# A change to a kernel

A Trainium2 kernel in raw Bass. Each change is traced through the code before it is run; then its result is given, and at the end why.

## The inputs

From the reference program:

~~~python
kernel_name = 'mk_gps_d1_gnn_r8_93bc4c'
~~~

The reference program's inputs, by name, type and shape:

~~~text
x: float32 [6250, 256]
src: int32 [106250]
dst: int32 [106250]
edge_weight: float32 [106250]
edge_weight_n2: float32 [106250]
L0_gnn_weight_low: float32 [256, 256]
L0_gnn_weight_high: float32 [256, 256]
L0_gnn_weight_mlp: float32 [256, 256]
L0_gnn_att_vec_low: float32 [256, 1]
L0_gnn_att_vec_high: float32 [256, 1]
L0_gnn_att_vec_mlp: float32 [256, 1]
L0_gnn_att_vec: float32 [3, 3]
L0_mix_w_qkv: float32 [256, 768]
L0_mix_b_qkv: float32 [768]
L0_mix_kln_g: float32 [32]
L0_mix_kln_b: float32 [32]
L0_mix_vln_g: float32 [32]
L0_mix_vln_b: float32 [32]
L0_mix_w1: float32 [256, 256]
L0_mix_b1: float32 [256]
L0_mix_w2: float32 [256, 256]
L0_mix_b2: float32 [256]
L0_ffn_attention_mask: float32 [8, 1, 1, 512]
L0_ffn_wr: float32 [256, 1]
L0_ffn_br: float32 [1]
L0_ffn_w1: float32 [256, 1024]
L0_ffn_b1: float32 [1024]
L0_ffn_w2: float32 [1024, 256]
L0_ffn_b2: float32 [256]
~~~

## The kernel

This version passes the check below. Parts that the changes do not touch are left out, as marked.

~~~python
from contextlib import ExitStack
import concourse.bass as bass
from concourse import mybir
F32 = mybir.dt.float32
F16 = mybir.dt.float16
I32 = mybir.dt.int32
U16 = mybir.dt.uint16
BF16 = mybir.dt.bfloat16
ALU = mybir.AluOpType
ACT = mybir.ActivationFunctionType
# ... lines 11 to 17 stand in the diff
GS = 10
# ... lines 19 to 26 stand in the diff
    return bass.ds(start, size)
def wait(eng, sem, value):
    if isinstance(value, int) and value <= 0:
        return
    eng.wait_ge(sem, value)
def build(nc, a, out):
    N, D = a["x"].shape
    E = a["src"].shape[0]
    HID = a["L0_ffn_w1"].shape[1]
    T = -(-N // P)
    TAIL = N - (T - 1) * P
    NB = 2 * T
    KD = D // P
    KF = HID // P
    HEADS, HC = 8, 32
    G = -(-E // (P * BB))
# ... lines 43 to 46 left out
    UNITS = GC // 2
    STEPS = PR * UNITS
    CAP = 2 * STEPS
    CHUNKS = G * STEPS
# ... lines 51 to 58 stand in the diff
    EARLY = 3
    Q = T // 2
    NW = 27
    FOUR = 4
    NQ = -(-T // FOUR)
# ... lines 64 to 70 stand in the diff
        sems = {}
        def S(name):
            if name not in sems:
                sems[name] = ctx.enter_context(nc.semaphore(name))
            return sems[name]
# ... lines 76 to 78 left out
        arena_a = sb("arena", [P, AW])
        def place_at(at, shape, dt=F32):
            n = 1
            for m in shape[1:]:
                n *= m
            width = n if dt in (F32, I32) else -(-n // 2)
            assert at + width <= AW, (at, shape)
            flat = arena_a[0:shape[0], at:at + width]
            if dt != F32:
                flat = flat.bitcast(dt)
            if len(shape) == 2:
                return flat
            names = "abcd"[:len(shape) - 1]
            return flat.rearrange(f"p ({' '.join(names)}) -> p {' '.join(names)}", **dict(zip(names, shape[1:])))
        class Region:
            def __init__(self, at):
                self.at = at
            def take(self, shape, dt=F32):
                t = place_at(self.at, shape, dt)
                n = 1
                for m in shape[1:]:
                    n *= m
                self.at += n if dt in (F32, I32) else -(-n // 2)
                return t
        base = sb("base", [P, T * D])
        side = sb("side", [P, T * D])
# ... lines 105 to 107 left out
        MIXED = r1.at
# ... lines 109 to 119 left out
        SORTED = r1.at
        oh = r1.take([P, BB, NB], BF16)
        prod = r1.take([P, BB, NB + GS], F16)
# ... lines 123 to 126 left out
        diag = r1.take([P, NB])
        rankf = r1.take([P, GROUPS * NB], F16)
        stage_rec = r1.take([P, 2, GC * 4])
        iota_q = r1.take([P, STEPS], U16)
        r2 = Region(MIXED)
        w1f = r2.take([P, KD, HID])
        w2f = r2.take([P, KF, D])
        wlow = r2.take([P, KD, D])
        whigh = r2.take([P, KD, D])
        att_rows = r2.take([P, 2, D])
# ... lines 137 to 144 stand in the diff
        cand = r2.take([P, 15])
        cnt = r2.take([P, 15])
        thr = r2.take([P, 2, 5])
# ... lines 148 to 159 stand in the diff
        def lead_take(where, shape, dt=F32):
            n = 1
            for m in shape[1:]:
                n *= m
            width = n if dt in (F32, I32) else -(-n // 2)
            at = lead[where]
            lead[where] = at + width
            assert lead[where] <= T * D
            flat = (base if where == "base" else side)[0:shape[0], at:at + width]
            if dt != F32:
                flat = flat.bitcast(dt)
            if len(shape) == 2:
                return flat
            names = "abcd"[:len(shape) - 1]
            return flat.rearrange(f"p ({' '.join(names)}) -> p {' '.join(names)}", **dict(zip(names, shape[1:])))
        digit = lead_take("base", [P, 3, SLOTS], I32)
        h12 = lead_take("base", [P, 2, SLOTS], BF16)
        oh2 = lead_take("base", [P, SLOTS * H2], BF16)
        oh1 = lead_take("side", [P, SLOTS * H1], BF16)
        grid = lead_take("base", [P, H1, HG], I32)
        grid_eq = lead_take("base", [P, H1, HG])
        jmask = lead_take("base", [P, HG])
        hmask = lead_take("base", [P, H1])
        spread = lead_take("base", [P, H2, H1, H2])
        hsel = lead_take("base", [P, G * H2, HG])
        hcnt = lead_take("base", [P, G, H2])
        cnt_i = lead_take("base", [P, G], I32)
        cnt_b = lead_take("base", [P, G], I32)
# ... lines 188 to 196 left out
        ddi = lead_take("base", [P, G], I32)
        dlo = lead_take("base", [P, G], I32)
        pclip = lead_take("side", [1, NR])
        pint = lead_take("side", [1, NR], I32)
        ptab = lead_take("side", [1, NR], I32)
        pparts = lead_take("side", [1, 3, T], I32)
        halfdiff = lead_take("side", [P, P])
        wqkv = lead_take("side", [P, KD, 3 * D])
        bqkv = lead_take("side", [P, 3 * D])
        wkv = lead_take("side", [P, KD, 2 * D])
        wq = lead_take("side", [P, KD, D])
        bkv = lead_take("side", [P, 2 * D])
        bkv3 = lead_take("side", [P, 2 * D], BF16)
        row32 = lead_take("side", [P, P], I32)
# ... lines 211 to 220 left out
        before = sb("before", [P, P], BF16)
# ... lines 222 to 239 left out
        packed = sb("packed", [1, T], I32)
# ... lines 241 to 265 left out
        here_nodes = sb("here_nodes", [P, 2, BK])
        sg = sb("sg", [P, 8, 3])
        nr = sb("nr", [P, 8])
        nri = sb("nri", [P, 2], I32)
# ... lines 270 to 276 left out
        bank = [ctx.enter_context(nc.psum_tensor(f"bank{i}", [P, 512], F32)) for i in range(8)]
        psT = bank[2].rearrange("p (k u n) -> p k u n", k=KD, u=2)
        KVB = (3, 4, 6, 7)
        RANKS = GROUPS * NB
        DEST = 320
        block = ctx.enter_context(nc.Block())
        def schedule(eng, slot):
            for n in range(2):
                slot(n, n, n, n + 1, n - 1, None, None)
            with eng.Fori(1, 5) as it:
                for par in range(2):
                    n = 2 * it + par
                    slot(n, par, n, n + 1, n - 1, None, None)
            for n in range(10, MIX + 2):
                slot(n, n % 2, n if n < NQ else None, n + 1 if n + 1 < NQ else None, n - 1 if n - 1 < NQ else None,
                     n - MIX if n >= MIX else None, n - MIX - 1 if n > MIX else None)
            with eng.Fori(8, 12) as it:
                for par in range(2):
                    n = 2 * it + par
                    slot(n, par, None, None, None, n - MIX, n - MIX - 1)
            for n in range(24, G):
                slot(n, n % 2, None, None, None, n - MIX if n - MIX < NQ else None, n - MIX - 1)
        def tiles_of(a):
# ... lines 300 to 319 stand in the diff
            stage(2, True, True, True, False)
            with eng.Fori(3, T) as i:
                stage(i, True, True, True, True)
# ... lines 323 to 327 left out
        def quad_rows(dram, a):
            v = dram[ds(a * FOUR * P, FOUR * P), :] if not isinstance(a, int) else dram[a * FOUR * P:(a + 1) * FOUR * P, :]
# ... lines 330 to 334 left out
        def _(sp):
            sp.wait_ge(S("raw_padded"), 3)
            for k, name in ((0, "src"), (3, "dst"), (1, "edge_weight"), (2, "edge_weight_n2")):
                v = a[name]
                dst = raw[:, k, :].bitcast(I32) if k in (0, 3) else raw[:, k, :]
                sem = S("src_loaded") if k == 0 else S("raw_loaded")
                with nc.allow_non_contiguous_dma(reason="the few edges beyond whole columns"):
# ... lines 342 to 344 left out
            sp.dma_start(bqkv[:, :], a["L0_mix_b_qkv"].rearrange("(o n) -> o n", o=1).to_broadcast([P, 3 * D])).then_inc(S("qkv_loaded"), 16)
            def load_x(a, par):
                wait(sp, S("xn_ready"), a - 1)
                sp.sem_inc(S("sp_tick"), 1)
# ... lines 349 to 353 left out
            def store_xn(a):
                sp.wait_ge(S("xn_ready"), a + 1)
                sp.sem_inc(S("sp_tick"), 1)
# ... lines 357 to 362 left out
            cols = dict(reason="biases by partition")
            sp.dma_start(att_mlp[:, :], a["L0_gnn_att_vec_mlp"].rearrange("d o -> o d").to_broadcast([P, D])).then_inc(S("w_loaded"), 16)
            sp.dma_start(br[:, :], a["L0_ffn_br"].rearrange("(o n) -> o n", o=1).to_broadcast([P, 1])).then_inc(S("w_loaded"), 16)
            sp.dma_start(att9[:, :], a["L0_gnn_att_vec"].rearrange("(o a) b -> o (a b)", o=1).to_broadcast([P, 9])).then_inc(S("w_loaded"), 16)
            for r, t in ((a["L0_mix_vln_g"], gam_v), (a["L0_mix_vln_b"], bet_v)):
                sp.dma_start(t[:, :], r.rearrange("(o n) -> o n", o=1).to_broadcast([P, HC])).then_inc(S("w_loaded"), 16)
            with nc.allow_non_contiguous_dma(**cols):
# ... lines 370 to 381 left out
            sp.dma_start(b2m[:, :], a["L0_mix_b2"].rearrange("(o n) -> o n", o=1).to_broadcast([P, D])).then_inc(S("w_loaded"), 16)
# ... lines 383 to 385 left out
            with sp.Fori(1, 5) as it:
                for par in range(2):
                    store_xn(2 * it + par)
                    load_x(2 * it + par + 2, par)
# ... lines 390 to 395 left out
            def load_mix(a, par):
                wait(sp, S("l3_ready"), a - 1)
                sp.sem_inc(S("sp_tick"), 1)
                one = tiles_of(a) == 1
                if one:
# ... lines 401 to 404 left out
                sp.sem_inc(S("sp_tick"), 1)
                wait(sp, S("mxt_done"), 2 * a)
                sp.sem_inc(S("sp_tick"), 1)
                if one:
# ... lines 409 to 413 left out
            with sp.Fori(1, 6) as it:
                for par in range(2):
                    load_mix(2 * it + par, par)
# ... lines 417 to 421 left out
            sp.dma_start(x1[:, :], a["L0_ffn_b2"].rearrange("(o n) -> o n", o=1).to_broadcast([P, D])).then_inc(S("b2f_loaded"), 16)
            for k, name in enumerate(("L0_gnn_att_vec_low", "L0_gnn_att_vec_high")):
                sp.dma_start(att_rows[:, k, :], a[name].rearrange("d o -> o d").to_broadcast([P, D])).then_inc(S("rows_loaded"), 16)
            sp.dma_start(wr[:, :], a["L0_ffn_wr"].rearrange("d o -> o d").to_broadcast([P, D])).then_inc(S("rows_loaded"), 16)
# ... lines 426 to 444 stand in the diff
            relay(0, 0)
            relay(0, 1)
            with sp.Fori(1, COLS // RR) as kk:
                relay(kk, 0)
                relay(kk, 1)
            for u in range(-(-(COLS % RR) // GR)):
                relay(COLS // RR, u, min(GR, COLS % RR - u * GR))
# ... lines 452 to 460 left out
        def _(pool):
            def const(ins):
                ins.then_inc(S("const"), 1)
            pool.memset(raw[:, 0, :].bitcast(I32)[:, FULL:SLOTS], NB * BK).then_inc(S("raw_padded"), 1)
            pool.memset(raw[:, 3, :].bitcast(I32)[:, FULL:SLOTS], 0).then_inc(S("raw_padded"), 1)
            pool.memset(raw[:, 1:3, FULL:SLOTS], 0.0).then_inc(S("raw_padded"), 1)
            const(pool.iota(grid[:, :, :], pattern=[[HG, H1], [1, HG]], base=0, channel_multiplier=-1))
# ... lines 468 to 491 left out
            def scatter(g, par):
                pool.wait_ge(S("rec_staged"), g + 1)
                pool.sem_inc(S("pool_tick"), 1)
                pool.wait_ge(S("idx_ready"), g + 1)
                pool.sem_inc(S("pool_tick"), 1)
                for u in range(UNITS):
                    pool.indirect_dma_start(
                        rec_dram, bass.IndirectOffsetOnAxis(ap=idx[0:PR, par, u:u + 1], axis=0),
                        stage_rec[0:PR, par, u * 8:(u + 1) * 8], None).then_inc(S(f"scattered{par}"), 16)
            with pool.Fori(0, G // 2) as it:
                scatter(2 * it, 0)
                scatter(2 * it + 1, 1)
            pool.wait_ge(S("xn_stored"), 16 * NQ)
            pool.wait_ge(S("mix_read"), NQ)
            pool.wait_ge(S("l3_ready"), NQ)
            def gather(kk, columns=RR):
                for v in range(columns):
# ... lines 509 to 521 stand in the diff
            gather(COLS // RR, COLS % RR)
            pool.wait_ge(S("w_ready"), T)
            pool.affine_select(out=wkey[:, T - 1:T], in_=wall[:, T - 1:T], compare_op=ALU.is_ge, fill=SENTINEL,
                               base=TAIL - 1, pattern=[[0, 1]], channel_multiplier=-1).then_inc(S("w_masked"), 1)
        @block.vector
        def _(dve):
            chain = [0]
            def step(ins, do_wait=True):
                chain[0] += 1
                ins.then_inc(S("dve_step"), 1)
                if do_wait:
                    dve.wait_ge(S("dve_step"), chain[0])
            dve.wait_ge(S("raw_padded"), 3)
            dve.wait_ge(S("src_loaded"), 16 * 2)
            src_i = raw[:, 0, :].bitcast(I32)
            step(dve.tensor_scalar(digit[:, 0, :], src_i, 6, None, ALU.logical_shift_right), False)
            step(dve.tensor_scalar(digit[:, 1, :], src_i, 9, None, ALU.logical_shift_right), False)
            step(dve.tensor_scalar(digit[:, 2, :], src_i, 6, H2 - 1, ALU.logical_shift_right, ALU.bitwise_and))
            step(dve.tensor_copy(h12[:, 0, :], digit[:, 1, :]), False)
            step(dve.tensor_copy(h12[:, 1, :], digit[:, 2, :]))
            for k, (o, w) in enumerate(((oh1, H1), (oh2, H2))):
# ... lines 543 to 552 left out
            for k in range(H2):
                w = H1 if k < NB - (H1 - 1) * H2 else H1 - 1
                step(dve.tensor_copy(spread[:, k, 0:w, k], hmask[:, 0:w]), False)
            step(dve.tensor_scalar(neg98[:, :], ident[:, NB:NB + 1], -1.0, None, ALU.mult), False)
            step(dve.tensor_copy(iota32[:, :], row32[:, :]), False)
            step(dve.tensor_copy(bkt[:, :], digit[:, 0, :]))
            step(dve.tensor_tensor(earlier[:, :, :], iota_b[:, 0:GS].unsqueeze(2).to_broadcast([P, GS, GS]),
                                   iota_b[:, 0:GS].unsqueeze(1).to_broadcast([P, GS, GS]), ALU.is_gt), False)
            step(dve.tensor_scalar(nbase[:, :], ramp[:, 0:NB], float(BK), None, ALU.mult), False)
            step(dve.tensor_copy(io64[:, :], ramp[:, 0:BK]), False)
            dve.wait_ge(S("raw_loaded"), 16 * 6)
            step(dve.tensor_copy(raw[:, 0, :], src_i), False)
            step(dve.tensor_copy(raw[:, 3, :], raw[:, 3, :].bitcast(I32)))
            step(dve.scalar_tensor_tensor(raw[:, 0, FULL:SLOTS], bkt[:, FULL:SLOTS], float(NB), raw[:, 0, FULL:SLOTS],
                                          ALU.is_lt, ALU.mult), False)
            M = H1 * HG
            PER = 10
            dve.wait_ge(S("hist_done"), 1)
            for n in range(0, G, PER):
                w = min(PER, G - n) * H2
                step(dve.tensor_tensor(hsel[0:M, n * H2:n * H2 + w, :],
                                       bank[2 + n // PER][0:M, 0:w * HG].rearrange("p (b j) -> p b j", j=HG),
                                       jmask[0:M, :].unsqueeze(1).to_broadcast([M, w, HG]), ALU.mult))
# ... lines 576 to 591 left out
            dve.wait_ge(S("gstart_ready"), 1)
            step(dve.tensor_copy(gstart[0:NR, :], bank[6][0:NR, 64:65]))
            dve.scalar_tensor_tensor(delta[0:NR, :], excl[0:NR, :], gstart[0:NR, 0:1], lposs[0:NR, :],
                                     ALU.add, ALU.subtract).then_inc(S("delta_ready"), 1)
# ... lines 596 to 605 stand in the diff
            step(dve.tensor_copy(ddi[0:NR, :], bank[7][0:NR, 0:G]))
            step(dve.tensor_scalar(dlo[0:NR, :], ddi[0:NR, :], 255, None, ALU.bitwise_and))
            step(dve.tensor_tensor(dig[0:NR, :, 0], ddi[0:NR, :], dlo[0:NR, :], ALU.subtract), False)
            step(dve.tensor_copy(dig[0:NR, :, 1], dlo[0:NR, :]))
# ... lines 610 to 612 left out
            def one_hot(g):
                dve.tensor_scalar(diag[0:NB, :], ident[0:NB, 0:NB], lpo[0:NB, ds(g, 1)], None, ALU.mult)
                for s in range(GROUPS):
                    ins = dve.tensor_tensor(oh[:, s * GS:(s + 1) * GS, :], bkt[:, ds(g * BB + s * GS, GS)].unsqueeze(2).to_broadcast([P, GS, NB]),
                                            iota_b[:, 0:NB].unsqueeze(1).to_broadcast([P, GS, NB]), ALU.is_equal)
                ins.then_inc(S("oh_ready"), 1)
            def find_ties(g):
                b = bkt3[:, ds(g * GROUPS, GROUPS), :]
                dve.tensor_tensor(same4, b.unsqueeze(3).to_broadcast([P, GROUPS, GS, GS]),
                                  b.unsqueeze(2).to_broadcast([P, GROUPS, GS, GS]), ALU.is_equal).then_inc(S("same_set"), 1)
                dve.wait_ge(S("same_set"), g + 1)
                dve.tensor_tensor(prod4[:, :, :, NB:NB + GS], same4, earlier[:, :, :].unsqueeze(1).to_broadcast([P, GROUPS, GS, GS]),
                                  ALU.mult).then_inc(S("ties_set"), 1)
            def pick_rank(g):
                dve.wait_ge(S("rank_copied"), g + 1)
                dve.tensor_tensor(prod4[:, :, :, 0:NB], oh[:, :, :].rearrange("p (s j) b -> p s j b", s=GROUPS),
                                  rankf[:, :].rearrange("p (s b) -> p s b", s=GROUPS).unsqueeze(2).to_broadcast([P, GROUPS, GS, NB]),
                                  ALU.mult).then_inc(S("prod_set"), 1)
            def place(g, par):
                dve.wait_ge(S("prod_set"), g + 1)
                dve.wait_ge(S("ties_set"), g + 1)
                with nc.allow_low_precision(reason="whole numbers below 2 ** 13"):
# ... lines 635 to 638 left out
                if not (isinstance(g, int) and g < 2):
                    dve.wait_ge(S("quot_ready"), GROUPS * g - GROUPS)
                dve.tensor_tensor(p32[:, par, :], posi[:, :], gci[:, :], ALU.subtract).then_inc(S("pos_ready"), 1)
            def cells(g):
                dve.tensor_tensor(cell[:, :, :], gci[:, :].unsqueeze(2).to_broadcast([P, BB, GC]),
                                  ramp[:, 0:GC].unsqueeze(1).to_broadcast([P, BB, GC]), ALU.is_equal).then_inc(S("cell_hot"), 1)
            def cell_records(g):
                dve.wait_ge(S("cell_hot"), g + 1)
                wait(dve, S("quot_used"), GROUPS * g)
                for s in range(GROUPS):
                    t = slice(s * GS, (s + 1) * GS)
                    dve.tensor_tensor(cellrec[:, t, :].rearrange("p t (f c) -> p t f c", f=4),
                                      cell[:, t, :].unsqueeze(2).to_broadcast([P, GS, 4, GC]),
                                      raw[:, :, ds(g * BB + s * GS, GS)].rearrange("p f t -> p t f").unsqueeze(3).to_broadcast([P, GS, 4, GC]),
                                      ALU.mult).then_inc(S("cellrec_ready"), 1)
            def step_mask(g):
                wait(dve, S("dest_done"), g)
                dve.tensor_scalar(steps[0:NT, :], iota_q[0:NT, :], lq[0:NT, ds(g, 1)], None, ALU.is_ge).then_inc(S("steps_set"), 1)
            def destinations(g, par):
                dve.wait_ge(S("dest_done"), g + 1)
                if not (isinstance(g, int) and g < 2):
# ... lines 660 to 693 left out
            def ln_moments(a, par):
# ... lines 695 to 699 left out
                dve.sem_inc(S("dve_tick"), 1)
# ... lines 701 to 738 left out
            def mix_out(a, par):
# ... lines 740 to 749 left out
                dve.tensor_tensor(xl[:, par, 0:m, :], side[:, ds(FOUR * a * D, m * D)].rearrange("p (t d) -> p t d", d=D),
                                  att_mlp[:, :].unsqueeze(1).to_broadcast([P, m, D]), ALU.mult).then_inc(S("l3_prod"), 1)
                dve.wait_ge(S("l3_prod"), a + 1)
                dve.tensor_reduce(l3[:, ds(FOUR * a, m)], xl[:, par, 0:m, :], AX.X, ALU.add).then_inc(S("l3_ready"), 1)
            def slot(g, par, kv, ln, post, mix, mixed):
                more = not (isinstance(g, int) and g == G - 1)
# ... lines 756 to 776 left out
                if isinstance(g, int) and g == NQ:
                    fold_w1()
                if more:
# ... lines 780 to 782 left out
                if more:
                    find_ties(g + 1)
                step_mask(g)
            def fold_kv():
# ... lines 787 to 795 left out
                gv = gam_v[:, :].unsqueeze(1).to_broadcast([P, nh, HC])
                bv1 = bet_v[:, :].unsqueeze(1).to_broadcast([P, P // HC, HC])
# ... lines 798 to 800 left out
                step(dve.tensor_scalar(kv_row[:, KD:2 * KD], bet_k[:, 0:1].to_broadcast([P, KD]), float(N), None, ALU.mult))
# ... lines 802 to 827 left out
            ln_moments(0, 0)
            ln_apply(0, 0)
            schedule(dve, slot)
# ... lines 831 to 858 stand in the diff
                    ins.then_inc(S("pa"), 1)
                    dve.wait_ge(S("pa"), n0 + k)
                dve.tensor_copy(lg[:, 2:3], l3[:, ds(i, 1)])
# ... lines 862 to 867 left out
                nxt(dve.scalar_tensor_tensor(att_prod[:, :, :], sg[:, 0, :].unsqueeze(1).to_broadcast([P, 3, 3]), 1.0, att_neg[:, :, :],
# ... lines 869 to 879 left out
                nxt(dve.scalar_tensor_tensor(x1[:, :], lh[:, 0:D], sg[:, 1, 0:1], base[:, ds(i * D, D)], ALU.mult, ALU.add), 8)
                dve.scalar_tensor_tensor(ybuf[:, :], lh[:, D:2 * D], sg[:, 1, 1:2], x1[:, :], ALU.mult, ALU.add).then_inc(S("lh_used"), 1)
                dve.wait_ge(S("lh_used"), i + 1)
                nxt(dve.scalar_tensor_tensor(x1[:, :], side[:, ds(i * D, D)], sg[:, 1, 2:3], ybuf[:, :], ALU.mult, ALU.add), 9)
                nxt(dve.bn_stats(st6[:, :], x1[:, :]), 10)
                dve.sem_inc(S("dve_tick"), 1)
# ... lines 886 to 888 left out
                nxt(dve.tensor_scalar(nri[:, 0:1], nr[:, 0:1].bitcast(I32), 1, None, ALU.logical_shift_right), 13)
                dve.tensor_scalar(nri[:, 1:2], nri[:, 0:1], -1.0, float(0x5F3759DF), ALU.mult, ALU.add).then_inc(S("x1_guess"), 1)
            def post_b(i):
# ... lines 892 to 895 left out
                dve.tensor_tensor(base[:, ds(i * D, D)], x1[:, :], x2n[:, :], ALU.add)
                dve.tensor_tensor_reduce(out=ybuf[:, :], in0=x2n[:, :], in1=wr[:, :], scale=1.0, scalar=0.0,
                                         op0=ALU.mult, op1=ALU.add, accum_out=nr[:, 5:6]).then_inc(S("w_sum"), 1)
                dve.wait_ge(S("w_sum"), i + 1)
                dve.tensor_scalar(wall[:, ds(i, 1)], nr[:, 5:6], br[:, 0:1], None, ALU.add).then_inc(S("w_ready"), 1)
                dve.wait_ge(S("w_ready"), i + 1)
# ... lines 902 to 922 stand in the diff
            wb = wkey[:, :].bitcast(I32)
            step(dve.tensor_scalar(keyi[:, 0, :], wb, 31, -2147483648, ALU.arith_shift_right, ALU.bitwise_or))
            step(dve.tensor_tensor(keyi[:, 1, :], wb, keyi[:, 0, :], ALU.bitwise_xor))
            step(dve.tensor_scalar(keyi[:, 2, :], keyi[:, 1, :], 16, None, ALU.logical_shift_right), False)
# ... lines 927 to 932 left out
            for part in range(2):
                key = keyf[:, 0 if part == 0 else 2, :]
                for r in range(4):
                    unit = float(16 ** (3 - r))
                    step(dve.tensor_scalar(cand[:, :], iota15[:, :], unit, thr[:, part, r:r + 1], ALU.mult, ALU.add))
                    step(dve.tensor_tensor(cmpb[:, :, :], key.unsqueeze(1).to_broadcast([P, 15, T]),
                                           cand[:, :].unsqueeze(2).to_broadcast([P, 15, T]), ALU.is_ge))
                    dve.tensor_reduce(cnt[:, :], cmpb[:, :, :], AX.X, ALU.add).then_inc(S("cnt_ready"), 1)
# ... lines 941 to 944 left out
                    step(dve.tensor_scalar(thr[:, part, r + 1:r + 2], kc[:, 15:16], unit, thr[:, part, r:r + 1], ALU.mult, ALU.add))
                if part == 0:
# ... lines 947 to 968 left out
            with dve.Fori(0, T) as i:
                dve.scalar_tensor_tensor(base[:, ds(i * D, D)], side[:, ds(i * D, D)], mask[:, ds(i, 1)],
                                         base[:, ds(i * D, D)], ALU.mult, ALU.add).then_inc(S("out_ready"), 1)
        @block.scalar
        def _(act):
            def quotients(g, s, par):
                at = (par + s) % 2
# ... lines 976 to 987 left out
            def stage_records(g, par):
# ... lines 989 to 994 left out
                act.activation(staged[:, :, 3:4].bitcast(I32), moved[:, :, 3:4], ACT.Copy).then_inc(S("rec_staged"), 1)
            def copy_xt(a, pr, n, done, ready):
                act.wait_ge(S(done), 2 * a + pr + 1)
                act.activation(xt[:, pr, :, 0:n, :], psT[:, :, 0:n, :], ACT.Copy).then_inc(S(ready), 1)
# ... lines 999 to 1021 left out
            def relu_mlp(a, pr, n):
                act.wait_ge(S("mlp_psum"), 2 * a + pr + 1)
                act.activation(side[:, ds((FOUR * a + 2 * pr) * D, n * D)], bank[5][:, 0:n * D], ACT.Relu).then_inc(S("mlp_ready"), 1)
            def slot(g, par, kv, ln, post, mix, mixed):
                more = not (isinstance(g, int) and g == G - 1)
# ... lines 1027 to 1064 left out
            def gelu(i, part):
                act.wait_ge(S("f1_psum"), 2 * i + part + 1)
# ... lines 1067 to 1069 left out
            def stage(i, here, before1, before2, before3):
                if before1:
                    act.wait_ge(S("acc_b"), i)
# ... lines 1073 to 1083 left out
                if before2:
                    act.wait_ge(S("xt_psum"), i - 1)
                    act.activation(x2t[:, :, :].rearrange("p k n -> p (k n)"), bank[6][:, 0:D], ACT.Copy).then_inc(S("x2t_ready"), 1)
                if here:
                    act.wait_ge(S("acc_a"), i + 1)
# ... lines 1089 to 1106 left out
                if before3:
                    act.wait_ge(S("y_psum"), i - 2)
                    act.wait_ge(S("w_ready"), i - 2)
                    act.activation(side[:, ds((i - 3) * D, D)], bank[7][:, 0:D], ACT.Copy, scale=wall[:, ds(i - 3, 1)]).then_inc(S("y_ready"), 1)
# ... lines 1111 to 1115 left out
        def _(pe):
            def mm(out_, lhsT, rhs, start, stop, **kw):
                return pe.matmul(out_, lhsT, rhs, start=start, stop=stop, **kw)
# ... lines 1119 to 1121 left out
            pe.wait_ge(S("digits_ready"), H1 + H2)
# ... lines 1123 to 1134 left out
            mm(bank[6][0:NR, 32:32 + G], before_f[0:NR, 0:NR], runs[0:NR, :], True, True).then_inc(S("lpos_ready"), 1)
            pe.wait_ge(S("totals_ready"), 1)
            mm(bank[6][0:NR, 64:65], before_f[0:NR, 0:NR], incl[0:NR, G - 1:G], True, True)
            mm(bank[6][0:1, 128:128 + NR], incl[0:NR, G - 1:G], before_f[0:NR, 0:NR], True, True).then_inc(S("gstart_ready"), 1)
            pe.wait_ge(S("delta_ready"), 1)
            mm(bank[7][0:NR, 0:G], halfdiff[0:NR, 0:NR], delta[0:NR, :], True, True).then_inc(S("diff_ready"), 1)
# ... lines 1141 to 1153 left out
            def chunk_dests(g):
                pe.wait_ge(S("steps_set"), g + 1)
                pe.wait_ge(S("rank_copied"), G if isinstance(g, int) and g == G - 1 else g + 2)
# ... lines 1157 to 1173 left out
            def transposes(a, pr, n, done, ready):
                wait(pe, S(ready), 2 * a + pr)
# ... lines 1176 to 1178 left out
                ins.then_inc(S(done), 1)
# ... lines 1180 to 1243 left out
            def kv_tail():
                add_kv(NQ - 1, 0, TAIL)
                W = D + 2 * KD
                mm(bank[5][:, 0:W], zero_b[:, 0:P], zero_b[:, 0:W], False, True, skip_group_check=True).then_inc(S("kv_summed"), 1)
            def slot(g, par, kv, ln, post, mix, mixed):
                more = not (isinstance(g, int) and g == G - 1)
                no_batch = isinstance(g, int) and g == 0
# ... lines 1251 to 1269 left out
                if isinstance(g, int) and g == NQ:
# ... lines 1271 to 1275 left out
                if post is not None and not (isinstance(g, int) and g == NQ):
# ... lines 1277 to 1295 left out
                if more:
                    ranks(g + 1)
            schedule(pe, slot)
            permute(G - 1, 1, 1)
            permute(G - 1, 2, 1)
            chunk_dests(G - 1)
# ... lines 1302 to 1316 stand in the diff
                    for k in range(KD):
                        ins = mm(bank[4 + part][:, (f % 4) * P:(f % 4 + 1) * P], w1f[:, k, f * P:(f + 1) * P], x2t[:, k, :],
                                 k == 0, k == KD - 1)
                return ins
            def down(lo, hi):
                for f in range(lo, hi):
                    ins = mm(bank[7][:, 0:D], fh[:, f, :], w2f[:, f, :], False, f == KF - 1)
# ... lines 1324 to 1330 stand in the diff
                        for h in range(2):
                            ins = pe.transpose(bank[2][:, k * D + h * P:k * D + (h + 1) * P], agg[:, h, k * P:(k + 1) * P], ident[:, :])
                    ins.then_inc(S("at_psum"), 1)
                if before3:
                    wait(pe, S("y_ready"), i - 3)
                    mm(bank[7][:, 0:D], ones_b[0:65, :], b2f3[0:65, :], True, False)
# ... lines 1337 to 1342 left out
                if before1:
                    pe.wait_ge(S("aggt_ready"), i)
                    wait(pe, S("lh_ready"), i - 1)
                    for v, w in enumerate((wlow, whigh)):
                        for k in range(KD):
                            ins = mm(bank[3][:, v * D:(v + 1) * D], aggt[:, k, v, :], w[:, k, :], k == 0, k == KD - 1)
# ... lines 1349 to 1355 stand in the diff
                    pe.wait_ge(S("x2t_ready"), i - 1)
                    for part in range(2):
# ... lines 1358 to 1366 stand in the diff
            def search_early():
                for r in range(EARLY):
                    count_total(r)
# ... lines 1370 to 1373 left out
            mm(bank[0][:, 64:64 + T], before[:, :], eqb[:, :], True, True)
            mm(bank[0][:, 128:128 + T], ones_b[:, :], eqb[:, :], True, True)
            mm(bank[0][:, 200:201], ones_f[:, :], kc[:, 1:2], True, True).then_inc(S("eq_done"), 1)
_INS = ["x", "src", "dst", "edge_weight", "edge_weight_n2",
# ... lines 1378 to 1396 left out
~~~

## The check

Each version is built for the chip and then run in the instruction-level simulator with its race detector on. The run must end, and the outputs must be finite and agree with the reference within bounds. A version can fail by a data race, a semaphore race, a deadlock, NaN or inf, wrong values, a read of memory that it has not written, or a refusal by the build. The simulator fills memory that was never written with NaN and refuses most reads of bytes that still belong to an earlier tile. The race detector takes semaphore waits and drains, with what follows from them, as order. Queue order serves between TensorE's matmuls and transposes, except in the row-tile case below; on another engine it does not order a compute instruction's write after an earlier compute instruction's read, whatever the distance. It also counts as data races, when nothing orders them, two engines on one PSUM bank and 32-partition quadrant, reads included; two matmuls from different row tiles of one tiling mode into one bank and quadrant; and two Pool instructions in which different Q7 cores both read or both write the same 16 partitions, the cores being counted from each operand's start partition. A wait on an engine's compute instruction covers its earlier compute instructions. Most reads of SBUF or PSUM bytes last written under another tensor's name are refused, padding included.

## Change 1, to the kernel above

~~~diff
--- before.py
+++ after.py
@@ -11,7 +11,7 @@
 AX = mybir.AxisListType
 P = 128
 BK = 64
-HALF = 8
+HALF = 16
 H1, H2 = 13, 8
 HG = 6
 BB = 30
@@ -19,8 +19,8 @@
 GROUPS = BB // GS
 GC = 32
 OFF = 2016
-GR = 16
-RR = 32
+GR = 32
+RR = 64
 EPS = 1e-5
 SENTINEL = -3.0e38
 def ds(start, size):
@@ -51,8 +51,8 @@
     NT = NB + 1
     NR = H1 * H2
     COLS = 2 * -(-(E + NB * G) // (2 * P))
-    PAIRS = COLS // 2
-    PBITS = (PAIRS - 1).bit_length()
+    CBITS = (COLS - 1).bit_length()
+    SEL = 12
     NG = -(-COLS // HALF)
     SCAT = 16 * UNITS
     KEEP = max(1, int(0.5 * N)) - 1
@@ -64,7 +64,7 @@
     MIX = NQ + 1
     assert D == 256 and HID == 1024 and T == 49 and NB < NT <= NR and G % 2 == 0 and G == 28
     assert BB * P + NB <= PR * GC and T == FOUR * (NQ - 1) + 1 and G == 2 * MIX and BB * P + NB - OFF <= 2048 and OFF % GC == 0 and BB % HG == 0 and FULL < SLOTS
-    assert CHUNKS * 2 < 2 ** 17 and NG * HALF * P // 2 <= CHUNKS and (COLS - GR) % 2 == 0 and (NB * BK) // (BK * H2) < H1
+    assert CHUNKS * 2 < 2 ** 17 and 3 * CBITS < 31 and GR > 4 and NG * HALF * P // 2 <= CHUNKS and (COLS - GR) % 2 == 0 and (NB * BK) // (BK * H2) < H1
     xn_dram = nc.dram_tensor("xn_rows", (N, D), F32).ap()
     rec_dram = nc.dram_tensor("sorted_records", (CHUNKS, 8), F32).ap()
     with ExitStack() as ctx:
@@ -137,8 +137,8 @@
         wr = r2.take([P, D])
         x1 = r2.take([P, D])
         x2n = r2.take([P, D])
-        cmpb = r2.take([P, 15, T])
         rring = r2.take([P, RR, 4])
+        x2t = r2.take([P, KD, P])
         wkey = r2.take([P, T])
         keyi = r2.take([P, 4, T], I32)
         keyf = r2.take([P, 4, T])
@@ -148,12 +148,12 @@
         mask = r2.take([P, T])
         assert r2.at <= SORTED
         r2 = Region(SORTED)
+        cmpb = place_at(SORTED, [P, 15, T])
         gring = r2.take([P, GR, D])
-        msel = r2.take([P, 4, P])
+        msel = r2.take([P, SEL, P])
         agg = r2.take([P, 2, D])
         aggt = r2.take([P, KD, 2, P])
         lh = r2.take([P, 2 * D])
-        x2t = r2.take([P, KD, P])
         lg_prod = r2.take([P, 2, D])
         fh = r2.take([P, KF, P])
         lead = {"base": 0, "side": 0}
@@ -300,20 +300,22 @@
             return 1 if isinstance(a, int) and a == NQ - 1 else FOUR
         def pairs_of(a):
             return ((0, 1),) if tiles_of(a) == 1 else ((0, 2), (1, 2))
-        def pair_ranges(eng, i):
-            v = eng.value_load(packed[0:1, ds(i, 1)], min_val=0, max_val=2 ** (3 * PBITS) - 1)
-            one = 2 ** PBITS
-            return [eng.snap(e, min_val=0, max_val=PAIRS - 1) for e in (v % one, (v // one) % one, v // (one * one))]
-        def bucket_pairs(eng, lo, hi, body):
-            body(lo, 0, True)
-            more = eng.snap(hi - lo, min_val=0, max_val=PAIRS - 1)
-            twos = eng.snap(more // 2, min_val=0, max_val=PAIRS // 2)
-            with eng.If(twos > 0):
-                with eng.Fori(0, twos) as t:
-                    body(lo + 2 * t + 1, 1, False)
-                    body(lo + 2 * t + 2, 0, False)
+        def col_ranges(eng, i):
+            v = eng.value_load(packed[0:1, ds(i, 1)], min_val=0, max_val=2 ** (3 * CBITS) - 1)
+            one = 2 ** CBITS
+            return [eng.snap(e, min_val=0, max_val=COLS - 1) for e in (v % one, (v // one) % one, v // (one * one))]
+        def bucket_cols(eng, lo, hi, side, body):
+            body(lo, 1, 8 + 2 * side, True)
+            more = eng.snap(hi - lo, min_val=0, max_val=COLS - 1)
+            fours = eng.snap(more // 4, min_val=0, max_val=COLS // 4)
+            with eng.If(fours > 0):
+                with eng.Fori(0, fours) as t:
+                    body(lo + 4 * t + 1, 2, 4 * side, False)
+                    body(lo + 4 * t + 3, 2, 4 * side + 2, False)
+            with eng.If(more % 4 > 1):
+                body(lo + (more & (2 ** CBITS - 4)) + 1, 2, 4 * side, False)
             with eng.If(more % 2 > 0):
-                body(hi, 1, False)
+                body(hi, 1, 9 + 2 * side, False)
         def pipeline(eng, stage, before_end=None):
             stage(0, True, False, False, False)
             stage(1, True, True, False, False)
@@ -426,19 +428,19 @@
             for par in range(2):
                 sp.wait_ge(S(f"scattered{par}"), SCAT * (G // 2))
             def load_records(group, ring):
-                src = rec_dram[ds(group * (P * HALF // 2), P * HALF // 2), :] if not isinstance(group, int) else \
-                    rec_dram[group * P * HALF // 2:(group + 1) * P * HALF // 2, :]
-                sp.dma_start(rring[:, ring * HALF:(ring + 1) * HALF, :].rearrange("p (t c) f -> p t (c f)", c=2),
-                             src.rearrange("(t p) f -> p t f", p=P)).then_inc(S(f"records{ring}"), 16)
+                flat = rec_dram.rearrange("c (h f) -> (c h) f", f=4)
+                src = flat[ds(group * (P * HALF), P * HALF), :] if not isinstance(group, int) else flat[group * P * HALF:(group + 1) * P * HALF, :]
+                with nc.allow_non_contiguous_dma(reason="one record to a partition"):
+                    sp.dma_start(rring[:, ring * HALF:(ring + 1) * HALF, :], src.rearrange("(t p) f -> p t f", p=P)).then_inc(S(f"records{ring}"), 16)
             for r in range(4):
                 load_records(r, r)
             def relay(kk, u, columns=GR):
                 k = 2 * kk + u
-                for j in range(columns):
-                    sp.wait_ge(S(f"gathered{j}"), 16 * k + 16)
-                    sp.sem_inc(S("g_ready"), 1)
-                    if j == GR // 2 - 1 and not (isinstance(k, int) and k == 0):
-                        sp.wait_ge(S("pair_free"), 8 * k + 1)
+                for j in range(columns // 2):
+                    sp.wait_ge(S(f"gathered{j}"), 32 * k + 32)
+                    sp.sem_inc(S("g_ready"), 2)
+                    if j == GR // 4 - 1 and not (isinstance(k, int) and k == 0):
+                        sp.wait_ge(S("col_free"), GR * k + 4)
                         for v in range(2):
                             if not (isinstance(k, int) and 2 * k + 2 + v >= NG):
                                 load_records(2 * k + 2 + v, 2 * (1 - u) + v)
@@ -509,13 +511,13 @@
                     if v % HALF == 0:
                         pool.wait_ge(S(f"records{v // HALF}"), 16 * kk + 16)
                         pool.sem_inc(S("pool_tick"), 1)
-                    free = 16 * kk + v // 2 - GR // 2 + 2
-                    if v % 2 == 0 and not (isinstance(free, int) and free <= 1):
-                        pool.wait_ge(S("pair_free"), free)
+                    free = RR * kk + v + 1 - GR + 4
+                    if v % 2 == 0 and not (isinstance(free, int) and free <= 0):
+                        pool.wait_ge(S("col_free"), free)
                         pool.sem_inc(S("pool_tick"), 1)
                     pool.indirect_dma_start(
                         gring[:, v % GR, :], None, xn_dram,
-                        bass.IndirectOffsetOnAxis(ap=rring[:, v, 3:4].bitcast(I32), axis=0)).then_inc(S(f"gathered{v % GR}"), 16)
+                        bass.IndirectOffsetOnAxis(ap=rring[:, v, 3:4].bitcast(I32), axis=0)).then_inc(S(f"gathered{v % GR // 2}"), 16)
             gather(0)
             with pool.Fori(1, COLS // RR) as kk:
                 gather(kk)
@@ -596,10 +598,10 @@
             step(dve.tensor_copy(pclip[:, :], bank[6][0:1, 128:128 + NR]))
             step(dve.memset(pclip[:, NB:NR], float(COLS * P - 1)))
             step(dve.tensor_copy(pint[:, :], pclip[:, :]))
-            step(dve.tensor_scalar(ptab[:, :], pint[:, :], 8, None, ALU.logical_shift_right))
+            step(dve.tensor_scalar(ptab[:, :], pint[:, :], 7, None, ALU.logical_shift_right))
             for k in range(3):
                 part = ptab[:, k:k + 2 * T].rearrange("p (t u) -> p t u", u=2)[:, :, 0]
-                step(dve.tensor_scalar(pparts[:, k, :], part, PBITS * k, None, ALU.logical_shift_left))
+                step(dve.tensor_scalar(pparts[:, k, :], part, CBITS * k, None, ALU.logical_shift_left))
             step(dve.tensor_tensor(packed[:, :], pparts[:, 0, :], pparts[:, 1, :], ALU.bitwise_or))
             dve.tensor_tensor(packed[:, :], packed[:, :], pparts[:, 2, :], ALU.bitwise_or).then_inc(S("ptab_ready"), 1)
             dve.wait_ge(S("diff_ready"), 1)
@@ -831,28 +833,29 @@
             destinations(G - 1, 1)
             dve.wait_ge(S("ptab_ready"), 1)
             dve.wait_ge(S("rows_loaded"), 16 * 3)
-            def select(b, pair, k, first):
-                it = dve.snap(pair + b)
-                gathered = dve.snap(2 * pair + 2)
-                at = dve.snap((pair % (RR // 2)) * 8)
+            def select(b, col, n, at_slot, first):
+                it = dve.snap(col + b)
+                gathered = dve.snap(col + n)
+                at = dve.snap((col % RR) * 4)
                 flat = rring[:, :, :].rearrange("p s f -> p (s f)")
-                free = dve.snap(2 * it + 2 if first else 2 * it)
+                free = dve.snap(it + 2 if first else it + 1)
                 dve.wait_ge(S("g_ready"), gathered)
                 dve.wait_ge(S("sel_used"), free)
-                for j in range(2):
-                    dve.scalar_tensor_tensor(msel[:, 2 * k + j, :].rearrange("p (v n) -> p v n", v=2), here_nodes[:, :, :],
-                                             flat[:, ds(at + 4 * j, 1)],
-                                             flat[:, ds(at + 4 * j + 1, 2)].unsqueeze(2).to_broadcast([P, 2, BK]),
+                for j in range(n):
+                    a_j = at if j == 0 else dve.snap(((col + j) % RR) * 4)
+                    dve.scalar_tensor_tensor(msel[:, at_slot + j, :].rearrange("p (v n) -> p v n", v=2), here_nodes[:, :, :],
+                                             flat[:, ds(a_j, 1)],
+                                             flat[:, ds(a_j + 1, 2)].unsqueeze(2).to_broadcast([P, 2, BK]),
                                              ALU.is_equal, ALU.mult).then_inc(S("sel_ready"), 1)
                 if not first:
-                    dve.sem_inc(S("pair_free"), 1)
-            def bucket(b, lo, hi):
+                    dve.sem_inc(S("col_free"), n)
+            def bucket(b, lo, hi, side_of):
                 if not (isinstance(b, int) and b == 0):
-                    dve.wait_ge(S("sel_ready"), 2 * (lo + b) + 2)
+                    dve.wait_ge(S("sel_ready"), lo + b + 1)
                 dve.tensor_scalar(here_nodes[:, :, :], io64[:, :].unsqueeze(1).to_broadcast([P, 2, BK]), nbase[:, ds(b, 1)], None,
                                   ALU.add).then_inc(S("nodes_set"), 1)
                 dve.wait_ge(S("nodes_set"), b + 1)
-                bucket_pairs(dve, lo, hi, lambda pair, k, first: select(b, pair, k, first))
+                bucket_cols(dve, lo, hi, side_of, lambda col, n, slot, first: select(b, col, n, slot, first))
             def post_a(i):
                 n0 = 13 * i
                 def nxt(ins, k):
@@ -902,21 +905,21 @@
             def stage(i, here, before1, before2, before3):
                 if here:
                     dve.sem_inc(S("dve_tick"), 1)
-                    lo, mid, hi = pair_ranges(dve, i)
+                    lo, mid, hi = col_ranges(dve, i)
                 if before2:
                     post_b(i - 2)
                 if here:
-                    bucket(2 * i, lo, mid)
+                    bucket(2 * i, lo, mid, 0)
                 if before1:
                     post_a(i - 1)
                 if here:
-                    bucket(2 * i + 1, mid, hi)
+                    bucket(2 * i + 1, mid, hi, 1)
             dve.wait_ge(S("b2f_loaded"), 16)
             three_parts(b2f3[:, :], x1[:, :], x2n[:, :], ybuf[:, 0:D // 2].bitcast(BF16))
             dve.sem_inc(S("b2f_ready"), 1)
             step(dve.tensor_scalar(att_neg[:, :, :], att9[:, :].rearrange("p (a b) -> p b a", a=3), -1.0 / 12.0, None, ALU.mult))
             step(dve.memset(const_1_5[:, :], 1.5))
-            dve.sem_inc(S("sel_ready"), 2)
+            dve.sem_inc(S("sel_ready"), 1)
             pipeline(dve, stage)
             step(dve.tensor_copy(wkey[:, 0:T - 1], wall[:, 0:T - 1]))
             dve.wait_ge(S("w_masked"), 1)
@@ -1302,15 +1305,16 @@
             pe.wait_ge(S("ptab_ready"), 1)
             pe.wait_ge(S("ffn_loaded"), 16 * 4)
             pe.wait_ge(S("rec_staged"), G)
-            def sum_pair(b, pair, k, first, acc):
-                ready = pe.snap(2 * (pair + b) + 2)
-                at = (pair % (GR // 2)) * (2 * D)
-                gathered = [gring[:, :, :].rearrange("p s d -> p (s d)")[:, ds(at + j * D, D)] for j in range(2)]
-                for j in range(2):
+            def sum_cols(b, col, n, at_slot, first, acc):
+                ready = pe.snap(col + b + 1)
+                gathered = [pe.snap(((col + j) % GR) * D) for j in range(n)]
+                rows = gring[:, :, :].rearrange("p s d -> p (s d)")
+                for j in range(n):
                     pe.wait_ge(S("sel_ready"), ready + j + 1)
-                    mm(acc[:, 0:D], msel[:, 2 * k + j, :], gathered[j], first and j == 0, False, skip_group_check=True).then_inc(S("sel_used"), 1)
-            def bucket(b, lo, hi, acc, done):
-                bucket_pairs(pe, lo, hi, lambda pair, k, first: sum_pair(b, pair, k, first, acc))
+                    mm(acc[:, 0:D], msel[:, at_slot + j, :], rows[:, ds(gathered[j], D)], first and j == 0, False,
+                       skip_group_check=True).then_inc(S("sel_used"), 1)
+            def bucket(b, lo, hi, side_of, acc, done):
+                bucket_cols(pe, lo, hi, side_of, lambda col, n, slot, first: sum_cols(b, col, n, slot, first, acc))
                 mm(acc[:, 0:1], zero_b[:, 0:P], zero_b[:, 0:1], False, True, skip_group_check=True).then_inc(S(done), 1)
             def up(part):
                 for f in range(part * KF // 2, (part + 1) * KF // 2):
@@ -1324,7 +1328,7 @@
                 return ins
             def stage(i, here, before1, before2, before3):
                 if here:
-                    lo, mid, hi = pair_ranges(pe, i)
+                    lo, mid, hi = col_ranges(pe, i)
                 if before1:
                     pe.wait_ge(S("agg_b"), i)
                     for k in range(KD):
@@ -1349,7 +1353,7 @@
                     ins.then_inc(S("lh_psum"), 1)
                 if here:
                     wait(pe, S("agg_a"), i)
-                    bucket(2 * i, lo, mid, bank[0], "acc_a")
+                    bucket(2 * i, lo, mid, 0, bank[0], "acc_a")
                 if before3:
                     down(0, KF).then_inc(S("y_psum"), 1)
                 if before2:
@@ -1358,9 +1362,9 @@
                         up(part).then_inc(S("f1_psum"), 1)
                 if here:
                     wait(pe, S("agg_b"), i)
-                    bucket(2 * i + 1, mid, hi, bank[1], "acc_b")
+                    bucket(2 * i + 1, mid, hi, 1, bank[1], "acc_b")
             pe.wait_ge(S("b2f_ready"), 1)
-            pe.sem_inc(S("sel_used"), 2)
+            pe.sem_inc(S("sel_used"), 3)
             def count_total(r):
                 pe.wait_ge(S("cnt_ready"), r + 1)
                 mm(bank[0][:, 0:15], ones_f[:, :], cnt[:, :], True, True).then_inc(S("cnt_total"), 1)
~~~

### Trace

1. Hunks in order.
- `HALF` 8→16, `GR` 16→32, `RR` 32→64.
- `CBITS`, `SEL = 12` replace `PAIRS`, `PBITS`; the assert gains `3 * CBITS < 31`.
- Layout: `x2t` moves to the first region; `cmpb` aliases `gring` at `SORTED`; `msel` gets 12 slots.
- `col_ranges`, `bucket_cols`: loops over columns, slots 8+2·side (first), 4·side.. (pairs), 9+2·side (odd last).
- `load_records`: one record per partition; `relay`: `gathered{j}` per pair, `g_ready` +2, wait on `col_free`.
- `gather`: new `free`, semaphore `gathered{v % GR // 2}`.
- `ptab` shift 8→7, packing by `CBITS`.
- `select`, `bucket` on VectorE: `sel_used`, `sel_ready`, `col_free`, `msel`, `rring`.
- `sel_ready` seed 2→1.
- `sum_cols`, `bucket` on TensorE; `sel_used` seed 2→3.

2. Sizes. G = 28, BB = 30 put E in (103680, 107520]; NB·G = 2744, so COLS lies in 832..862 and CBITS = 10; 30 < 31 holds. NG·HALF·64 is at most 864·64 = 55296 against `CHUNKS`; `PR` is left out, so that assert cannot be evaluated. `COLS % RR` is even, so `columns // 2` is whole. Shift 7 gives position // 128, which matches the view `(t p) f` of `flat`: record r sits in column r // 128, partition r % 128.

3. Space. `gring` grows by 16·256·4 = 16 KiB, `msel` by 8·128·4 = 4 KiB, `x2t` leaves 1 KiB. The first region gains 1024 + 512 bytes and loses `cmpb`, 15·49·4 = 2940 bytes, so `r2.at <= SORTED` loosens. The line defining `AW` is left out; no total can be formed.

4. `bucket_cols` coverage. more = 0: only lo. more = 3: no fours, pair at lo+0+1 (lo+1, lo+2), then hi = lo+3. more = 7: lo+1..lo+4, pair at lo+5, then hi. Every column from lo to hi is handled once. Bucket b+1 starts at bucket b's hi, so shared columns count twice and the selection for column c of bucket b has global index s = c + b.

5. `sel_ready`. Seed 1, so selection s raises it to s+2. TensorE waits `ready + j + 1` = col+b+j+2 = s+2. The `bucket` wait lo+b+1 is the value after selection lo+b−1, the previous bucket's last, which closes the overwrite of `here_nodes`.

6. `sel_used`. Seed 3, so value v means matmuls 0..v−4 are complete. First body waits it+2: matmuls ≤ it−2. Other bodies wait it+1: matmuls ≤ it−3. Slot reuse: a pair at `4*side` was last used at it−4, it−3, both covered; the same for `4*side+2` and for the `more % 4 > 1` pair. Slot 8+2·side was last used two buckets back, index ≤ it−2: covered. Slot 9+2·side: last use two buckets back, then at least one selection of the other side and this bucket's first, so ≤ it−3: covered. No deadlock, since the waits name only earlier selections. For it = 0 the wait is 2 ≤ 3.

7. `col_free` against `gring`. The count equals the highest column selected in non-first bodies, raised after that body's waits. Pool, at even column c = 64kk+v, waits c−27 before overwriting the slots of c−32 and c−31. First live wait: v = 28, value 1. For c = 32 the value is 5. A body with start col and width n reaching c−27 has col ≥ c−28, so matmuls ≤ col+b−3 ≥ c−31+b are complete. Uses of column c−31 come from buckets b' ≤ b with index c−31+b', so both slots are free with no margin to spare. Progress: `select` of col needs `g_ready` ≥ col+n; the gather of column col+1 needs `col_free` ≥ col−26 while the count stands at col−1 or more. No cycle.

8. Is the `col_free` wait a semaphore race? Increments of 2 can step over the waited value (4→6 past 5), but all come from the VectorE sequencer in program order after its waits; the increment that meets the wait is unique. The same holds for `g_ready` from SP: `col + n` odd is met by the pair's +2.

9. `gathered{j}`. Columns 32k+2j and 32k+2j+1 each add 16; `relay` waits 32k+32, the full count of both. The Trainium skill, "DMA: Bandwidth & Descriptors", warns that DMAs in flight on one semaphore can fill each other's count. Could round k+1 add early? Its first DMA on that semaphore, c = 32(k+1)+2j, follows the wait `col_free` ≥ 32k+2j+5, which follows a `select` that waited `g_ready` ≥ about 32k+2j+6, raised by SP after this very wait. Ordered. Trip k = 0, j = 0: wait 32, next round needs `col_free` 5. Middle k = 10, j = 15: wait 352, next needs 355.

10. `rring` reload. At j = 7 of relay k, SP waits 32k+4 and loads groups 2k+2, 2k+3 over groups 2k−2, 2k−1, columns 32k−32..32k−1. Pool's index reads finished under relay k−1's waits. VectorE's reads: matmuls ≤ (32k+3)+b−3 complete, and each waited `sel_ready` for its selection, so selections of columns ≤ 32k−1 are complete. Ring for k = 1, u = 1: groups 4, 5 into rings 0, 1, matching group % 4. Reachability: `g_ready` = 32k+16 at that point lets `col_free` pass 32k+4. `records{r}` waits 16kk+16 match one load per ring per 64 columns; the next load follows gathers that came after Pool's wait.

11. Tail. With a partial relay of fewer than 16 columns j = 7 never comes, and the skipped groups 2k+2.. lie beyond COLS. For a full relay in the loop, k ≤ 25 loads groups up to 53; if COLS < 850, NG may be 52 or 53 and the runtime k skips no load, reading rows up to 54·2048 of `flat`. `CHUNKS` covers all scattered positions plus capacity, but `PR` is left out, so bounds and written state of those rows cannot be settled. The last loop trip has kk = COLS//64 − 1 = 12, k = 24, 25: groups 50..53.

12. `x2t` moved. ScalarE writes it after `xt_psum`, TensorE reads after `x2t_ready`; it lies beside `rring` with no overlap, both being views of `arena`. Earlier users of those bytes finish in the mixing phase, which precedes the stage pipeline through `rows_loaded`, `l3_ready`; the exact lines are left out.

13. `cmpb` over `gring` slots 0..2 (735 words). VectorE writes it after `pipeline(dve, stage)`, whose `post_a`, `post_b` of the last tile depend through ScalarE on `acc_b`, raised by the closing matmul after all summing matmuls. Gather writes: are all complete? `pclip[:, NB:NR]` = COLS·128−1 makes the last hi = COLS−1, so the last `select` waits `g_ready` ≥ COLS, covering every gather. It is written before being read.

14. New operands. `pe.snap` offsets and `dve.snap` for `a_j` are register values over SBUF, fp32, element aligned; wrap at column 63→64 and 31→32 is handled per j by the modulo. One more `If` and more snaps raise register use; the Trainium skill does not say the limit.

15. Weighing. All printed counts close. Open items rest on unseen lines: `AW`, `CHUNKS`, registers. The riskiest new access is the gather overwriting the slot of column c−31, closed exactly by `free = RR * kk + v + 1 - GR + 4` with `free = dve.snap(it + 2 if first else it + 1)` and the seed of 3. The version is expected to pass.

Verdict before the run: it passes the check (chance of passing: 62 in 100).

### Result

The version passed the check. It also gave the right result on a Trainium2 chip.

## Why change 1 passed

A near version failed with a data race:

~~~text
RaceCondition: Single-core race (core 0)
WRITE(arena) without proper synchronization with prior op READ(arena) which is DVE instruction #1857, but this WRITE is only synchronized with DVE instructions through #1856. The current op is SDMA packets on HWDGE queue of SP (qSPDynamicHW) engines 0,1,2,3,4,5,6,7,8,9,10,11,12,13,14,15 (#120 on engine 0).
[cut]
~~~

From that version to this one:

~~~diff
--- before.py
+++ after.py
@@ -441,5 +441,5 @@
                     sp.sem_inc(S("g_ready"), 2)
                     if j == GR // 4 - 1 and not (isinstance(k, int) and k == 0):
-                        sp.wait_ge(S("col_free"), GR * k + 2)
+                        sp.wait_ge(S("col_free"), GR * k + 4)
                         for v in range(2):
                             if not (isinstance(k, int) and 2 * k + 2 + v >= NG):
~~~

The tight place is the reload of `rring` by `load_records`, which overwrites columns 32k−32..32k−1 that `select` reads on VectorE.

`dve.sem_inc(S("col_free"), n)` is a sequencer increment. The Trainium skill, "PSUM — Partial Sum Buffer", states that such an increment does not signal completion of earlier engine instructions. It carries only the waits before it; inside a bucket, after its first `col_free` increment, the one that bounds the finished selections is `sel_used` ≥ `it + 1`. With the seed of 3, that wait covers matmuls up to index it−3, and through `sel_ready` the selections they waited for. This counting comes from the code.

`col_free` equals col+n−1 of the last body that is not a bucket's first. With `GR * k + 4`, a pair meeting the wait has col ≥ 32k+3, so selections up to 32k+b are complete. The last read to cover is column 32k−1, index at most 32k−1+b.

With `GR * k + 2`, col can be 32k+1. That covers only 32k+b−2, one selection short. The message agrees: an SP DMA writes `arena`, ordered through #1856, while the read is #1857. The pair is likely `load_records` and the `scalar_tensor_tensor` of column 32k−1; the message names only `arena`. By this count `+ 3` would just suffice (not run). The effect of `+ 2` on a chip is not run either.

The trace in hindsight. Step 10 decided it: "matmuls ≤ (32k+3)+b−3 complete" recounts to 32k+b, one more than the 32k−1+b needed. Step 15 ranked the `gring` overwrite as the riskiest access; that count has no margin and holds, but the near version failed on an SP write, likely the `rring` reload. Steps 2, 3, 11 and 12 rested on left-out lines (`PR`, `AW`, the earlier users of the bytes now under `x2t`), and step 14 left register use open. The pass settles these for the tested input: the asserts hold, the layout fits, and the tail loads raise no bounds or unwritten-read fault.

To carry over. When a ring's size or counting unit changes and the slot is freed by a sequencer `sem_inc`, work out which reads the waits before that increment prove complete. Check each waiter's threshold against the last reader of the overwritten slot, using the widest step by which the counter can reach it.
